# A change to a kernel

A Trainium2 kernel in raw Bass. Each change is traced through the code before it is run; then its result is given, and at the end why.

## The inputs

From the reference program:

~~~python
kernel_name = 'mk_adj_preln_d4_adj_r2_7f5823'
~~~

The reference program's inputs, by name, type and shape:

~~~text
x: float32 [4096, 128]
adj: float32 [4096, 4096]
L0_gnn_weight: float32 [128, 128]
L0_gnn_bias: float32 [128]
L1_gnn_beta: float32 [1]
L2_gnn_W: float32 [128, 128]
L2_gnn_b: float32 [128]
L3_gnn_kernels: float32 [2, 128, 64]
L3_gnn_att_kernels: float32 [2, 128]
~~~

## The kernel

This version passes the check below. Parts that the changes do not touch are left out, as marked.

~~~python
from contextlib import ExitStack
import concourse.bass as bass
from concourse import mybir
P = 128
F = 128
N = 4096
T = N // P
HEADS = 2
FH = F // HEADS
NB = 512
J = N // NB
GRID = P // HEADS
CHUNK = 4
CHUNKS = T // CHUNK
KEEP = 32
KEY0 = 134 * P
GATHERS = 4
SAFE = 80.0
LN_EPS = 1e-5
COS_EPS = 1e-7
TINY = 1e-18
F32_MIN = -3.4028234663852886e38
ALU = mybir.AluOpType
ACT = mybir.ActivationFunctionType
# ... lines 25 to 30 left out
AX_X = mybir.AxisListType.X
RMAX = bass.bass_isa.ReduceOp.max
RADD = bass.bass_isa.ReduceOp.add
class Tally:
    def __init__(self, sem):
        self.sem, self.n = sem, 0
    def up(self, ins):
        ins.then_inc(self.sem, 1)
        self.n = self.n + 1
        return ins
    def wait(self, eng):
        eng.wait_ge(self.sem, self.n)
class looped:
    def __init__(self, eng, count, *tallies):
        self.eng, self.count, self.tallies = eng, count, tallies
    def __enter__(self):
        self.cm = self.eng.Fori(0, self.count)
        i = self.cm.__enter__()
        self.base = [t.n for t, _ in self.tallies]
        for (t, per), b in zip(self.tallies, self.base):
            t.n = i * per + b
        return i
    def __exit__(self, *exc):
        r = self.cm.__exit__(*exc)
        for (t, per), b in zip(self.tallies, self.base):
            t.n = b + self.count * per
        return r
def build(nc, x, adj_t, w0, b0, beta, w2t, b2, k3, att, out):
    with ExitStack() as ctx:
        def sb(name, shape, dt):
            return ctx.enter_context(nc.sbuf_tensor(name, shape, dt))
        sems = {}
        def sem(name):
            if name not in sems:
                sems[name] = ctx.enter_context(nc.semaphore(name))
            return sems[name]
        rows_dram = nc.dram_tensor("score_rows", (3, HEADS, N), F32).ap()
        list_dram = nc.dram_tensor("dense_rows", (2 * N, 1), I32).ap()
        table = nc.dram_tensor("v_table", (N + 1, F), F32).ap()
        deg_dram = nc.dram_tensor("deg_rows", (N,), F32).ap()
        adj8 = sb("adj8", [P, T, N], FP8)
        ONE8 = 56.0
        adj_u8 = adj8[:].bitcast(U8)
        arena = sb("arena", [P, 73984 // 4], F32)
        def view(at, nbytes, dt):
            v = arena[:, at // 4:(at + nbytes) // 4]
            return v if dt == F32 else v.bitcast(dt)
        SPLIT_W = 3 * F + 2
        CP_W = HEADS * (FH + 1)
# ... lines 80 to 83 left out
        STAGES, TQ, NQ = 4, 4, 256
        stage = view(49408, 16384, F32).rearrange("p (s t n) -> p s t n", s=STAGES, n=NQ)
        key_diag = view(41088, 8192, BF16).rearrange("p (t k) -> p t k", k=P)
# ... lines 87 to 103 left out
        xr = view(0, 16384, F32).rearrange("p (i f) -> p i f", f=F)
        ht = view(16384, 16384, F32)
# ... lines 106 to 110 left out
        inv_bc = view(49408, 16384, F32)
        work = view(65792, 8192, F32).rearrange("p (b c) -> p b c", c=NB)
# ... lines 113 to 117 left out
        ident = sb("ident", [P, P], F32)
        ident_bf = sb("ident_bf", [P, P], BF16)
        ones = sb("ones", [P, P], F32)
        w0s = sb("w0s", [P, F], F32)
        w2s = sb("w2s", [P, F], F32)
        b0s = sb("b0s", [P, F], F32)
        b2s = sb("b2s", [P, F], F32)
        k3s = sb("k3s", [P, F + 2], F32)
        small = sb("small", [P, 512], F32)
        stats = small[:, 0:192].rearrange("p (i c) -> p i c", c=6)
        mv = small[:, 192:256].rearrange("p (i c) -> p i c", c=2)
        rstd = small[:, 256:288]
        degs = small[:, 288:320]
        degp = small[:, 320:352]
        none = small[:, 352:384]
        normp = small[:, 384:416]
        neg_eps_inv = normp
        misc = small[:, 416:512]
        eps_col = misc[:, 0:1]
        beta_col = misc[:, 1:2]
        nbeta = misc[:, 2:3]
        rowmax = misc[:, 3:4]
        rinv = misc[:, 4:8]
        zero_col = misc[:, 8:9]
        rowmax2 = misc[:, 27:28]
        trange = misc[:, 9:17]
# ... lines 144 to 146 left out
        s_col = misc[:, 25:27]
# ... lines 148 to 151 left out
        key_col = misc[:, 28:29]
# ... lines 153 to 161 left out
        ps = ctx.enter_context(nc.psum_tensor("ps", [P, 8, NB], F32))
        x_rows = x.rearrange("(i q) f -> q i f", q=P)
        out_rows = out.rearrange("(i q) f -> q i f", q=P)
        adj_spread = adj_t.rearrange("(p t) n -> p t n", p=P)
        def spread(a, t, k=1):
            v = a.rearrange("f (p t) -> f t p", t=T)
            if isinstance(t, int) and k == 1:
                return v[:, t, :]
            return v[:, bass.ds(t, k), :].rearrange("f o p -> f (o p)")
        QB = N // NQ
        QT = T // TQ
        HB = 4 * NB
        block = ctx.enter_context(nc.Block())
        def wait_reg(eng, s, value):
            eng.wait_ge(s, value)
            eng.sem_inc(sem("waits_passed"), 1)
        def tile(a, i):
            return a[:, bass.ds(i, 1), :].rearrange("p o f -> p (o f)")
        def col(a, i):
            return a[:, bass.ds(i, 1)]
        def blk(a, j, w=NB):
            return a[:, bass.ds(j * w, w)]
        @block.sync
        def _(sp):
            sp.dma_start(x0, x_rows).then_inc(sem("x0_in"), 16)
            for dst, src in ((w0s[:], w0), (w2s[:], w2t),
                             (k3s[:, 0:F].rearrange("p (h f) -> p h f", h=HEADS), k3.rearrange("h d f -> d h f")),
                             (b0s[:], b0.partition_broadcast(P)), (b2s[:], b2.partition_broadcast(P)),
                             (beta_col, beta.partition_broadcast(P))):
                sp.dma_start(dst, src).then_inc(sem("w_in"), 16)
            with sp.Fori(0, QB) as b:
                for q in range(QT):
                    sp.wait_ge(sem("cast"), b * QT + q + 1)
                    sp.dma_start(stage[:, q % STAGES], adj_spread[:, q * TQ:(q + 1) * TQ, bass.ds(b * NQ, NQ)]
                                 ).then_inc(sem(f"adj_in{q % STAGES}"), 16)
            sp.wait_ge(sem("agg0_used"), 2 + T)
            with nc.allow_non_contiguous_dma(reason="one word per node, once"):
                sp.dma_start(deg_dram.rearrange("(i q) -> q i", q=P), degs).then_inc(sem("deg_out"), 16)
            sp.wait_ge(sem("deg_out"), 16)
            sp.dma_start(degp, deg_dram.rearrange("(p t) -> p t", p=P)).then_inc(sem("deg_in"), 16)
            for u in range(2):
                sp.wait_ge(sem(f"v_stored{u}"), 16 * (T // 2))
            sp.wait_ge(sem("key_ps"), CHUNKS * T)
            sp.dma_start(tp, table[0:N].rearrange("(p t) f -> p t f", p=P)).then_inc(sem("tp_in"), 16)
            sp.wait_ge(sem("row_put"), 16 * T)
            sp.dma_start(rows_list, list_dram[0:N].rearrange("n o -> o n")).then_inc(sem("rows_in"), 16)
            sp.wait_ge(sem("pooled"), 1)
            sp.dma_start(xr, x_rows).then_inc(sem("xr_in"), 16)
            sp.wait_ge(sem("x2"), 1)
            sp.dma_start(work[:, 0, 0:HEADS * F], att.rearrange("h f -> (h f)").partition_broadcast(P)
                         ).then_inc(sem("att_in"), 16)
            sp.wait_ge(sem("rowt"), 1)
            sp.dma_start(rows_dram[0:2].rearrange("r h (i q) -> (r h i) q", q=P), rowt[:, 0, :]
                         ).then_inc(sem("rows_out"), 16)
            sp.dma_start(rows_dram[2].rearrange("h (i q) -> (h i) q", q=P), rowt[2 * T:P, 1, :]
                         ).then_inc(sem("rows_out"), 16)
            sp.wait_ge(sem("rows_out"), 32)
            with sp.Fori(0, J // 2) as j2:
                for u in range(2):
                    sp.wait_ge(sem("x3b"), j2 * 2 + u + 1)
                    sp.dma_start(rows[:, u].rearrange("p r h n -> p (r h) n"),
                                 rows_dram.rearrange("r h n -> (r h) n")[:, bass.ds((j2 * 2 + u) * NB, NB)]
                                 .partition_broadcast(P)).then_inc(sem(f"rows_in{u}"), 16)
            sp.wait_ge(sem("x3"), 1)
            sp.dma_start(out_rows, xr).then_inc(sem("out_stored"), 16)
            sp.wait_ge(sem("out_stored"), 16)
        def dve_front(dve, c, tag, src, ring):
            c.wait(dve)
            for i in range(T):
                c.up(nc.vector.bn_stats(stats[:, i, :], src[:, i, :]))
            c.wait(dve)
            for i in range(T):
                c.up(nc.vector.bn_aggr(mv[:, i, :], stats[:, i, :]))
            c.wait(dve)
            nc.vector.memset(eps_col, LN_EPS).then_inc(sem("var" + tag), 1)
            dve.wait_ge(sem("std" + tag), 1)
            c.up(nc.vector.reciprocal(rstd, rstd))
            c.wait(dve)
            with dve.Fori(0, J // 2) as g2:
                for u in range(2):
                    dve.wait_ge(sem("yt" + tag), g2 * 2 + u + 1)
                    for k in range(4):
                        i = g2 * 8 + u * 4 + k
                        ins = nc.vector.tensor_scalar(ring[:, u, k * F:(k + 1) * F], tile(src, i),
                                                      tile(mv, i)[:, 0:1], col(rstd, i), ALU.subtract, ALU.mult)
                    ins.then_inc(sem("y" + tag), 1)
        def pe_front(pe, tag, ring):
            pe.sem_inc(sem("yt" + tag), 2)
            with pe.Fori(0, J // 2) as g2:
                for u in range(2):
                    pe.wait_ge(sem("y" + tag), g2 * 2 + u + 1)
                    pe.wait_ge(sem("ht" + tag), g2 * 2 + u + 1)
                    for k in range(4):
                        ins = nc.tensor.transpose(ps[:, u, k * F:(k + 1) * F], ring[:, u, k * F:(k + 1) * F], ident[:])
                    ins.then_inc(sem("yt" + tag), 1)
        def act_front(act, tag, dst):
            act.sem_inc(sem("ht" + tag), 2)
            act.wait_ge(sem("var" + tag), 1)
            nc.scalar.activation(rstd, mv[:, :, 1], ACT.Sqrt, bias=eps_col).then_inc(sem("std" + tag), 1)
            with act.Fori(0, J // 2) as g2:
                for u in range(2):
                    act.wait_ge(sem("yt" + tag), g2 * 2 + u + 3)
                    nc.scalar.activation(blk(dst, g2 * 2 + u), ps[:, u, :], ACT.Relu).then_inc(sem("ht" + tag), 1)
        def pe_features(pe, tag, h, w):
            pe.wait_ge(sem("ht" + tag), 2 + J)
            for g2 in range(J // 2):
                for u in range(2):
                    pe.wait_ge(sem("g_read" + tag), g2 * 2 + u + 1)
                    for k in range(4):
                        ins = nc.tensor.matmul(ps[:, 2 + u, k * F:(k + 1) * F], spread(h, g2 * 8 + u * 4 + k), w,
                                               start=True, stop=True)
                    ins.then_inc(sem("g" + tag), 1)
        def act_features(act, tag, ring, dst):
            with act.Fori(0, J // 2) as g2:
                for u in range(2):
                    act.wait_ge(sem("g_read" + tag), g2 * 2 + u + 3)
                    nc.scalar.activation(dst[:, bass.ds(g2 * 8 + u * 4, 4), 0:F],
                                         ring[:, u].rearrange("p (k f) -> p k f", f=F), ACT.Copy
                                         ).then_inc(sem("part1" + tag), 1)
        def dve_features(dve, c, tag, ring, dst, scale):
            dve.sem_inc(sem("g_read" + tag), 2)
            dve.wait_ge(sem("y" + tag), J)
            c.up(nc.vector.memset(dst[:, :, 3 * F], 1.0))
            with looped(dve, J // 2, (c, 6)) as g2:
                for u in range(2):
                    t0 = g2 * 8 + u * 4
                    dve.wait_ge(sem("g" + tag), g2 * 2 + u + 1)
                    for k in range(4):
                        o, i = ring[:, u, k * F:(k + 1) * F], ps[:, 2 + u, k * F:(k + 1) * F]
                        if scale is None:
                            ins = nc.vector.tensor_copy(o, i)
                        else:
                            ins = nc.vector.tensor_scalar(o, i, col(scale, t0 + k), None, ALU.mult)
                    ins.then_inc(sem("g_read" + tag), 1)
                    r = ring[:, u].rearrange("p (k f) -> p k f", f=F)
                    d = [dst[:, bass.ds(t0, 4), s * F:(s + 1) * F] for s in range(3)]
                    dve.wait_ge(sem("part1" + tag), g2 * 2 + u + 1)
                    c.up(nc.vector.tensor_tensor(r, r, d[0], ALU.subtract))
                    c.wait(dve)
                    c.up(nc.vector.tensor_copy(d[1], r))
                    c.wait(dve)
                    c.up(nc.vector.tensor_tensor(d[2], r, d[1], ALU.subtract))
            c.wait(dve)
            nc.vector.memset(zero_col, 0.0).then_inc(sem("split" + tag), 1)
        def pe_aggregate(pe, i, u, tag, src, width, credit_wait):
            pe.wait_ge(sem("agg" + tag + "_used"), credit_wait)
            for t in range(T):
                ins = nc.tensor.matmul(ps[:, u, 0:width], adj8[:, t, i * P:(i + 1) * P], src[:, t, 0:width],
                                       start=(t == 0), stop=(t == T - 1))
            ins.then_inc(sem("agg" + tag), 1)
        @block.gpsimd
        def _(pool):
            nc.gpsimd.memset(ident[:], 0.0).then_inc(sem("id0"), 1)
            nc.gpsimd.memset(ones[:], 1.0).then_inc(sem("id0"), 1)
            nc.gpsimd.iota(grid[:], [[1, GRID]], base=0, channel_multiplier=0,
                           allow_small_or_imprecise_dtypes=True).then_inc(sem("id0"), 1)
            pool.wait_ge(sem("id0"), 3)
            nc.gpsimd.affine_select(out=ident[:], in_=ident[:], compare_op=ALU.not_equal, fill=1.0, base=0,
                                    pattern=[[-1, P]], channel_multiplier=1).then_inc(sem("ident"), 1)
            nc.gpsimd.iota(key_col, [[0, 1]], base=P, channel_multiplier=1,
                           allow_small_or_imprecise_dtypes=True).then_inc(sem("key_col"), 1)
            pool.wait_ge(sem("key_col"), 1)
            pool.wait_ge(sem("ident"), 1)
            pool.wait_ge(sem("split0"), 1)
            for t in range(T):
                ins = nc.gpsimd.tensor_scalar(key_diag[:, t, :], ident[:], key_col, float(2 ** t), ALU.mult, ALU.mult)
            ins.then_inc(sem("key_diag"), 1)
            with pool.Fori(0, T // 2) as b:
                for u in range(2):
                    pool.wait_ge(sem("v"), b * 2 + u + 1)
                    pool.dma_start(table[bass.ds((b * 2 + u) * P, P), :], vring[:, u, :]
                                   ).then_inc(sem(f"v_stored{u}"), 16)
            pool.wait_ge(sem("agg0"), T)
            nc.gpsimd.memset(tri, 0.0).then_inc(sem("tri0"), 1)
            pool.wait_ge(sem("tri0"), 1)
            pool.dma_start(table[N:N + 1, :], tri[0:1, :]).then_inc(sem("zero_row"), 16)
# ... lines 338 to 340 left out
            nc.gpsimd.affine_select(out=tri, in_=tri, compare_op=ALU.is_ge, fill=1.0, base=0,
                                    pattern=[[-1, P]], channel_multiplier=1).then_inc(sem("tri"), 1)
            nc.gpsimd.iota(ids, [[P, T]], base=0, channel_multiplier=1).then_inc(sem("ids"), 1)
            pool.wait_ge(sem("flag"), 1)
            nc.gpsimd.partition_all_reduce(tile_max[:, 0, :], seen, P, RMAX).then_inc(sem("tile_max"), 1)
            nc.gpsimd.partition_all_reduce(tile_max[:, 1, :], flag, P, RADD).then_inc(sem("tile_max"), 1)
            pool.wait_ge(sem("ids"), 1)
            pool.wait_ge(sem("pos"), 1)
            for i in range(T):
                pool.indirect_dma_start(list_dram, bass.IndirectOffsetOnAxis(pos[:, i:i + 1].bitcast(U32), 0),
                                        ids[:, i:i + 1], None).then_inc(sem("row_put"), 16)
            for u in range(2):
                pool.wait_ge(sem(f"v_stored{u}"), 16 * (T // 2))
            with pool.Fori(0, T) as i:
                turns = pool.value_load(control[0:1, 0, bass.ds(i, 1)], min_val=1, max_val=KEEP // GATHERS)
# ... lines 356 to 360 left out
                        pool.wait_ge(sem("used"), turn * GATHERS + half * h + h)
                        nc.gpsimd.tensor_copy(index_now[:, half * h:(half + 1) * h],
                                              index[:, bass.ds(i, 1), bass.ds(k * GATHERS + half * h, h)].rearrange(
                                                  "p o k -> p (o k)")).then_inc(sem("index_now"), 1)
                        wait_reg(pool, sem("index_now"), turn * 2 + half + 1)
                        for s in range(half * h, (half + 1) * h):
                            pool.indirect_dma_start(gathered[:, s, :], None, table,
                                                    bass.IndirectOffsetOnAxis(index_now[:, s:s + 1].bitcast(U32), 0)
                                                    ).then_inc(sem(f"gathered{s}"), 16)
            pool.wait_ge(sem("unit"), J)
            for j in range(J):
                for t in range(T):
                    pool.wait_ge(sem("pv1"), j * T + t + 1)
                    nc.gpsimd.tensor_scalar(work[:, t % 4, :], inv_bc[:, j * NB:(j + 1) * NB], neg_eps_inv[:, t:t + 1], 1.0,
                                            ALU.mult, ALU.add).then_inc(sem("den1"), 1)
            pool.wait_ge(sem("trange"), 1)
            nc.gpsimd.partition_all_reduce(trange[:, 4:8], trange[:, 0:4], P, RMAX).then_inc(sem("trange_all"), 1)
            def masks(bounded):
                for g in range(J * T):
                    for h in range(HEADS):
                        w = work3[:, g % 4, h, :]
                        pool.wait_ge(sem(f"exp3_{h}"), g + 1)
                        if bounded:
                            nc.gpsimd.tensor_scalar(w, w, 2.0, 0.0, ALU.min, ALU.max).then_inc(sem("bound3"), 1)
                            pool.wait_ge(sem("bound3"), g * HEADS + h + 1)
                        nc.gpsimd.tensor_tensor(w, w, adj8[:, g % T, g // T * NB:(g // T + 1) * NB], ALU.mult
                                                ).then_inc(sem(f"prob3_{h}"), 1)
            pool.wait_ge(sem("wide"), 1)
            is_wide = pool.value_load(wide[0:1, :], min_val=0, max_val=1)
            with pool.If(is_wide > 0):
                masks(True)
            with pool.If(is_wide < 1):
                masks(False)
        @block.scalar
        def _(act):
            act_front(act, "0", ht0)
            act_features(act, "0", ring0, gs)
            act.sem_inc(sem("cast"), STAGES)
            with act.Fori(0, QB) as b:
                for q in range(QT):
                    act.wait_ge(sem(f"adj_in{q % STAGES}"), b * (16 * (QT // STAGES)) + 16 * (q // STAGES) + 16)
                    nc.scalar.activation(adj_u8[:, q * TQ:(q + 1) * TQ, bass.ds(b * NQ, NQ)], stage[:, q % STAGES],
                                         ACT.Copy, scale=ONE8).then_inc(sem("cast"), 1)
            act.sem_inc(sem("vt"), 2)
            with act.Fori(0, J // 2) as g2:
                for u in range(2):
                    act.wait_ge(sem("vt_ps"), g2 * 2 + u + 1)
                    nc.scalar.activation(blk(vt, g2 * 2 + u), ps[:, u, :], ACT.Copy).then_inc(sem("vt"), 1)
            act.wait_ge(sem("rows_in"), 16)
            act.wait_ge(sem("control"), 1)
            count = act.value_load(control[0:1, 2, T - 1:T], min_val=0, max_val=N)
            with act.If(count > 0):
                with act.Fori(0, count) as r:
                    n = act.value_load(rows_list[:, bass.ds(r, 1)], min_val=0, max_val=N - 1)
                    act.wait_ge(sem("mask"), r * 2 + 2)
                    nc.scalar.activation(column[:], adj_u8[:, :, bass.ds(n, 1)].rearrange("p t o -> p (t o)"),
                                         ACT.Copy, scale=1.0 / ONE8).then_inc(sem("column"), 1)
            act_front(act, "1", ht)
            act.sem_inc(sem("hp"), 2)
            with act.Fori(0, J // 2) as g2:
                for u in range(2):
                    act.wait_ge(sem("hp_ps"), g2 * 2 + u + 1)
                    nc.scalar.activation(hp[:, bass.ds(g2 * 8 + u * 4, 4), 0:F],
                                         ps[:, 2 + u].rearrange("p (k f) -> p k f", f=F), ACT.Copy
                                         ).then_inc(sem("hp"), 1)
            act.wait_ge(sem("sumsq"), 1)
            nc.scalar.activation(normp, normp, ACT.Sqrt).then_inc(sem("normp"), 1)
            act.sem_inc(sem("sumsq_bc"), 2)
            with act.Fori(0, J // 2) as g2:
                for u in range(2):
                    act.wait_ge(sem("sumsq_bc"), g2 * 2 + u + 1)
                    nc.scalar.activation(work[:, u, :], blk(ht, g2 * 2 + u), ACT.Square).then_inc(sem("sq"), 1)
                    act.wait_ge(sem("sumsq_bc"), g2 * 2 + u + 3)
                    nc.scalar.activation(blk(inv_bc, g2 * 2 + u), ps[:, u, :], ACT.Sqrt).then_inc(sem("norm_bc"), 1)
            nc.scalar.preload_act_table(ACT.Exp)
            act.wait_ge(sem("beta"), 1)
            with act.Fori(0, J) as j:
                with act.Fori(0, T // 4) as tt:
                    for u in range(4):
                        act.wait_ge(sem("cos1"), j * T + tt * 4 + u + 5)
                        nc.scalar.activation(work[:, u, :], work[:, u, :], ACT.Exp, bias=nbeta, scale=beta_col
                                             ).then_inc(sem("exp1"), 1)
            act_front(act, "2", ht)
            act.wait_ge(sem("deg1"), 1)
            nc.scalar.activation(degs, degs, ACT.Sqrt).then_inc(sem("deg_sqrt"), 1)
            nc.scalar.activation(degp, degp, ACT.Sqrt).then_inc(sem("deg_sqrt"), 1)
            act_features(act, "2", work, gs2)
            act_front(act, "3", ht)
# ... lines 449 to 466 left out
            def ez(j, b, t, u):
                act.wait_ge(sem("pv3"), j * T + t + 1)
                for h in range(HEADS):
                    ins = nc.scalar.activation(work3[:, u, h, :], rows[:, b, 0, h, :], ACT.Exp,
                                               bias=tile(tneigh, t)[:, h:h + 1])
                ins.then_inc(sem("ez3"), 1)
            def weights(j, t, u):
                for h in range(HEADS):
                    act.wait_ge(sem(f"score3_{h}"), j * T + t + 1)
                    nc.scalar.activation(work3[:, u, h, :], work3[:, u, h, :], ACT.Exp
                                         ).then_inc(sem(f"exp3_{h}"), 1)
            def rows_ready(j, b):
                act.wait_ge(sem(f"rows_in{b}"), (j - b) * 8 + 16)
# ... lines 480 to 501 left out
        def _(pe):
            pe.wait_ge(sem("ident"), 1)
# ... lines 504 to 506 left out
            pe.wait_ge(sem("split0"), 1)
            def aggregate0(i, t0, t1):
                if t0 == 0:
                    if i % (NQ // P) == 0:
                        pe.wait_ge(sem("cast"), i // (NQ // P) * QT + STAGES + QT)
                    pe.wait_ge(sem("agg0_used"), i + 1)
                for t in range(t0, t1):
                    ins = nc.tensor.matmul(ps[:, i % 2, 0:3 * F + 1], adj8[:, t, i * P:(i + 1) * P], gs[:, t, 0:3 * F + 1],
                                           start=(t == 0), stop=(t == T - 1))
                if t1 == T:
                    ins.then_inc(sem("agg0"), 1)
            aggregate0(0, 0, T)
            pe.wait_ge(sem("key_diag"), 1)
            for i in range(T):
                for k in range(CHUNKS):
# ... lines 522 to 531 left out
            pe.wait_ge(sem("flag"), 1)
            nc.tensor.matmul(ps[:, 2, 0:T], tri, flag, start=True, stop=True).then_inc(sem("rank"), 1)
            pe.wait_ge(sem("tp_in"), 16)
            pe.wait_ge(sem("agg0_used"), 2 + T)
            for g2 in range(J // 2):
                for u in range(2):
# ... lines 538 to 563 left out
                    ins.then_inc(sem("pooled_ps"), 1)
            pe_front(pe, "1", work)
            pe.wait_ge(sem("ht1"), 2 + J)
            for g2 in range(J // 2):
                for u in range(2):
                    pe.wait_ge(sem("hp"), g2 * 2 + u + 1)
                    for k in range(4):
                        ins = nc.tensor.transpose(ps[:, 2 + u, k * F:(k + 1) * F], spread(ht, g2 * 8 + u * 4 + k), ident[:])
                    ins.then_inc(sem("hp_ps"), 1)
            with pe.Fori(0, J // 2) as g2:
                for u in range(2):
                    pe.wait_ge(sem("sq"), g2 * 2 + u + 1)
                    nc.tensor.matmul(ps[:, u, :], ones[:], work[:, u, :], start=True, stop=True
                                     ).then_inc(sem("sumsq_bc"), 1)
            pe.wait_ge(sem("unit"), J)
            pe.wait_ge(sem("hp"), 2 + J)
            pe.sem_inc(sem("pv1"), 4)
            def dots(j, t, u, g):
                pe.wait_ge(sem("cos1"), g + 1)
                nc.tensor.matmul(ps[:, u, :], spread(ht, t), blk(ht, j), start=True, stop=True).then_inc(sem("dot1"), 1)
            def weigh(t, u, g, first, last):
                pe.wait_ge(sem("prob1"), g + 1)
                for s in range(4):
                    ins = nc.tensor.matmul(ps[:, 4 + s, 0:F + 1], work[:, u, s * P:(s + 1) * P], tile(hp, t)[:, 0:F + 1],
                                           start=first, stop=last)
                ins.then_inc(sem("pv1"), 1)
            def block1(j, last_block):
                pe.wait_ge(sem("x1b"), j + 1)
                for t in range(T):
                    weigh(t, t % 4, j * T + t, t == 0, t == T - 1)
                    if t + 4 < T:
                        dots(j, t + 4, t % 4, j * T + t + 4)
                    elif not last_block:
                        dots(j + 1, t + 4 - T, t % 4, j * T + t + 4)
# ... lines 598 to 609 left out
            pe.wait_ge(sem("ht3"), 2 + J)
            pe.wait_ge(sem("att"), 1)
            for g2 in range(T // 4):
                for u in range(2):
# ... lines 614 to 639 left out
            def weigh3(j, b, t, u, first, last):
                for h in range(HEADS):
                    pe.wait_ge(sem(f"prob3_{h}"), j * T + t + 1)
                    for s in range(4):
                        ins = nc.tensor.matmul(ps[:, 4 * b + s, h * CP_W:(h + 1) * CP_W],
                                               work3[:, u, h, s * P:(s + 1) * P],
                                               cp[:, bass.ds(t, 1), :, :].rearrange("p o h f -> p (o h f)"),
                                               start=(first and h == 0), stop=(last and h == 1), skip_group_check=True)
                ins.then_inc(sem("pv3"), 1)
# ... lines 649 to 659 left out
        @block.vector
        def _(dve):
            c = Tally(sem("dve_chain"))
            c.up(nc.vector.memset(zero_col, 0.0))
            dve.wait_ge(sem("ident"), 1)
            c.up(nc.vector.tensor_copy(ident_bf[:], ident[:]))
            dve.wait_ge(sem("x0_in"), 16)
            dve_front(dve, c, "0", x0, ring0)
            dve_features(dve, c, "0", ring0, gs, None)
            dve.wait_ge(sem("w_in"), 16 * 6)
            dve.sem_inc(sem("agg0_used"), 2)
            m = Tally(sem("match_chain"))
            def add0(i, u, stored):
                v = vring[:, u, :]
                dve.wait_ge(sem("agg0"), i + 1)
                if stored is not None:
                    dve.wait_ge(sem(f"v_stored{u}"), stored)
                c.up(nc.vector.tensor_reduce(v, ps[:, u, 0:3 * F].rearrange("p (s f) -> p f s", s=3), AX_X, ALU.add))
                nc.vector.tensor_copy(col(degs, i), ps[:, u, 3 * F:3 * F + 1]).then_inc(sem("agg0_used"), 1)
                yield
                c.wait(dve)
                c.up(nc.vector.tensor_tensor(v, v, b0s[:], ALU.add))
                yield
                c.wait(dve)
                nc.vector.tensor_scalar(v, v, 0.0, None, ALU.max).then_inc(sem("v"), 1)
                yield
            def keep(i, u, k):
                if k == 0:
                    wait_reg(dve, sem("ranked"), i * CHUNKS + CHUNKS)
                if k == 2 * (KEEP // 8) - 1:
                    m.wait(dve)
                    m.up(nc.vector.tensor_copy(tile(keys, i), best))
                    return
                if k or not isinstance(i, int) or i:
                    wait_reg(dve, m.sem, m.n)
                eight = best[:, k // 2 * 8:(k // 2 + 1) * 8]
                if k % 2 == 0:
                    m.up(nc.vector.max(eight, slots[:, u, :]))
                else:
                    m.up(nc.vector.match_replace(slots[:, u, :], eight, slots[:, u, :], 0.0))
            def rank0(i, u, stored, first=False):
                adds = add0(i, u, stored)
                for k in range(CHUNKS):
                    wait_reg(dve, sem("key_ps"), i * CHUNKS + k + 1)
                    nc.vector.max(slots[:, u, k * 8:(k + 1) * 8], ps[:, 4 + k % 4, :]).then_inc(sem("ranked"), 1)
                    if not first:
                        keep(i - 1, 1 - u, k)
                    if 2 <= k < 5:
                        next(adds)
            rank0(0, 0, None, True)
            rank0(1, 1, None)
            with looped(dve, T // 2 - 1, (c, 4), (m, 4 * (KEEP // 8))) as b:
                rank0(b * 2 + 2, 0, b * 16 + 16)
                rank0(b * 2 + 3, 1, b * 16 + 16)
            for k in range(2 * (KEEP // 8)):
                keep(T - 1, 1, k)
            m.wait(dve)
            dve.wait_ge(sem("agg0_used"), 2 + T)
            c.up(nc.vector.tensor_scalar(none, degs, 0.0, F32_MIN, ALU.is_equal, ALU.mult))
            allk = keys.rearrange("p i k -> p (i k)")
# ... lines 720 to 785 left out
            def dense_half(r, half):
                if half:
                    dve.wait_ge(sem("mask_used"), r * 2 + 3)
                wait_reg(dve, sem("mask"), r * 2 + half + 3)
                nc.vector.tensor_tensor_reduce(junk, vt[:, half * HB:(half + 1) * HB],
                                               ps[:, 4 * half:4 * half + 4, :].rearrange("p b n -> p (b n)"), 1.0,
                                               rowmax if half else 0.0, ALU.mult, ALU.max,
                                               rowmax2 if half else rowmax).then_inc(sem("mask_used"), 1)
                if half:
                    n = dve.value_load(rows_list[:, bass.ds(r, 1)], min_val=0, max_val=N - 1)
                    dve.wait_ge(sem("mask_used"), r * 2 + 4)
                    nc.vector.tensor_copy(col(dt_, n), rowmax2).then_inc(sem("row_max"), 1)
            with dve.Fori(0, T) as i:
                turns = dve.value_load(control[0:1, 0, bass.ds(i, 1)], min_val=1, max_val=KEEP // GATHERS)
# ... lines 800 to 814 left out
            with dve.If(dense * 2 > every):
                with dve.If((every & 1) > 0):
                    dense_half(every >> 1, 1)
                with dve.Fori((every + 1) >> 1, dense) as r:
                    dense_half(r, 0)
                    dense_half(r, 1)
            nc.vector.memset(zero_col, 0.0).then_inc(sem("pooled"), 1)
            dve.wait_ge(sem("xr_in"), 16)
            dve.sem_inc(sem("x0"), 2)
            with dve.Fori(0, J // 2) as g2:
                for u in range(2):
                    dve.wait_ge(sem("pooled_ps"), g2 * 2 + u + 1)
                    four = pooled[:, bass.ds(g2 * 8 + u * 4, 4), :].rearrange("p k f -> p (k f)")
                    nc.vector.tensor_tensor(four, four, ps[:, u, :], ALU.max).then_inc(sem("x0"), 1)
                    dve.wait_ge(sem("x0"), g2 * 2 + u + 3)
                    for k in range(4):
# ... lines 831 to 842 left out
            c.wait(dve)
            nc.vector.memset(zero_col, 0.0).then_inc(sem("sumsq"), 1)
            c.up(nc.vector.tensor_scalar(nbeta, beta_col, -1.0, None, ALU.mult))
            c.wait(dve)
            nc.vector.tensor_tensor(nbeta, nbeta, beta_col, ALU.min).then_inc(sem("beta"), 1)
            dve.wait_ge(sem("normp"), 1)
            c.up(nc.vector.tensor_scalar(normp, normp, TINY, None, ALU.max))
            c.wait(dve)
            c.up(nc.vector.reciprocal(normp, normp))
            c.wait(dve)
            c.up(nc.vector.tensor_scalar(neg_eps_inv, normp, -COS_EPS, None, ALU.mult))
            with looped(dve, J, (c, 2)) as j:
                dve.wait_ge(sem("norm_bc"), j + 1)
                r = blk(inv_bc, j)
                c.up(nc.vector.tensor_scalar(r, r, TINY, None, ALU.max))
                wait_reg(dve, c.sem, c.n)
                c.up(nc.vector.reciprocal(r, r))
                c.wait(dve)
                nc.vector.tensor_tensor(blk(ht, j), blk(ht, j), r, ALU.mult).then_inc(sem("unit"), 1)
            dve.sem_inc(sem("cos1"), 4)
            dve.sem_inc(sem("x1b"), 1)
            with looped(dve, J, (c, 1)) as j:
                with dve.Fori(0, T // 4) as tt:
                    def cosines(u):
                        g = j * T + tt * 4 + u
                        w = work[:, u, :]
                        dve.wait_ge(sem("den1"), g + 1)
                        dve.wait_ge(sem("dot1"), g + 1)
                        nc.vector.tensor_tensor(w, w, ps[:, u, :], ALU.mult).then_inc(sem("cos1"), 1)
                    def masked(u):
                        w = work[:, u, :]
                        dve.wait_ge(sem("exp1"), j * T + tt * 4 + u + 1)
                        nc.vector.tensor_tensor(w, w, adj_u8[:, bass.ds(tt * 4 + u, 1), bass.ds(j * NB, NB)].rearrange(
                            "p o n -> p (o n)"), ALU.mult).then_inc(sem("prob1"), 1)
                    cosines(0)
                    cosines(1)
# ... lines 879 to 887 left out
                for s in range(4):
                    ins = nc.vector.scalar_tensor_tensor(tile(xr, j * 4 + s), ps[:, 4 + s, 0:F], rinv[:, s:s + 1],
                                                         tile(xr, j * 4 + s), ALU.mult, ALU.add)
                ins.then_inc(sem("x1b"), 1)
            dve.wait_ge(sem("x1b"), 1 + J)
            dve.wait_ge(sem("deg_in"), 16)
            for d in (degs, degp):
                c.up(nc.vector.tensor_scalar(d, d, 1.0, 1e-12, ALU.add, ALU.max))
            c.wait(dve)
            nc.vector.memset(zero_col, 0.0).then_inc(sem("deg1"), 1)
            dve_front(dve, c, "2", xr, work)
            dve.wait_ge(sem("deg_sqrt"), 2)
            for d in (degs, degp):
                c.up(nc.vector.reciprocal(d, d))
            c.wait(dve)
            for t in range(T):
                d = spread(adj8[:, t, :], t)
                c.up(nc.vector.tensor_tensor(d, d, ident[:], ALU.add, saturate=False))
            dve_features(dve, c, "2", work, gs2, degp)
            dve.sem_inc(sem("agg2_used"), 2)
            with looped(dve, T // 2, (c, 4)) as b:
                for u in range(2):
                    i = b * 2 + u
                    a = work[:, u, 0:F]
                    dve.wait_ge(sem("agg2"), i + 1)
                    nc.vector.tensor_reduce(a, ps[:, u, 0:3 * F].rearrange("p (s f) -> p f s", s=3), AX_X, ALU.add
                                            ).then_inc(sem("agg2_used"), 1)
                    dve.wait_ge(sem("agg2_used"), i + 3)
                    c.up(nc.vector.scalar_tensor_tensor(a, a, col(degs, i), b2s[:], ALU.mult, ALU.add))
                    c.wait(dve)
                    c.up(nc.vector.scalar_tensor_tensor(tile(xr, i), a, 0.0, tile(xr, i), ALU.max, ALU.add))
            c.wait(dve)
            nc.vector.memset(zero_col, 0.0).then_inc(sem("x2"), 1)
            for t in range(T):
                d = spread(adj8[:, t, :], t)
                c.up(nc.vector.tensor_tensor(d, d, ident[:], ALU.subtract, saturate=False))
            dve.wait_ge(sem("att_in"), 16)
            for h in range(HEADS):
                for which, dst in ((0, s_col[:, h:h + 1]), (1, k3s[:, F + h:F + h + 1])):
                    c.wait(dve)
                    c.up(nc.vector.tensor_tensor_reduce(work[:, 1, 0:FH], k3s[:, h * FH:(h + 1) * FH],
                                                        work[:, 0, h * F + which * FH:h * F + (which + 1) * FH],
                                                        1.0, 0.0, ALU.mult, ALU.add, dst))
            c.wait(dve)
            c.wait(dve)
            nc.vector.memset(zero_col, 0.0).then_inc(sem("att"), 1)
            dve_front(dve, c, "3", xr, work)
            dve.wait_ge(sem("cp"), 2 + T // 2)
            c.up(nc.vector.memset(cp[:, :, :, FH], 1.0))
            tv = tneigh.rearrange("p t h -> p h t")
            c.up(nc.vector.tensor_reduce(trange[:, 0:2], tv, AX_X, ALU.max))
            c.up(nc.vector.tensor_reduce(trange[:, 2:4], tv, AX_X, ALU.min))
            c.wait(dve)
            nc.vector.tensor_scalar(trange[:, 2:4], trange[:, 2:4], -1.0, None, ALU.mult).then_inc(sem("trange"), 1)
            dve.wait_ge(sem("trange_all"), 1)
            c.up(nc.vector.tensor_tensor(tstep, trange[:, 4:6], trange[:, 6:8], ALU.add))
# ... lines 944 to 946 left out
            c.wait(dve)
            nc.vector.tensor_scalar(wide, range_max, SAFE, None, ALU.is_gt).then_inc(sem("wide"), 1)
            c.up(nc.vector.tensor_scalar(tstep, tstep, 1.0 / GRID, None, ALU.mult))
            c.wait(dve)
# ... lines 951 to 958 left out
            c.wait(dve)
            nc.vector.memset(zero_col, 0.0).then_inc(sem("ind"), 1)
            for g in range(J):
                dve.wait_ge(sem("cnt"), g + 1)
# ... lines 963 to 965 left out
                nc.vector.tensor_reduce(steps[:, 4 * g:4 * g + 4, :], reach.rearrange("p (i h k) -> p i h k", i=4, h=HEADS),
                                        AX_X, ALU.add).then_inc(sem("reach"), 1)
                dve.wait_ge(sem("reach"), g + 1)
            dve.wait_ge(sem("s_ps"), 1)
# ... lines 970 to 982 left out
            c.wait(dve)
            nc.vector.tensor_scalar(m_row, m_row, 1.0, None, ALU.add).then_inc(sem("cols"), 1)
            dve.sem_inc(sem("x3b"), 2)
            def scores(j, b, t, u):
                dve.wait_ge(sem("ez3"), j * T + t + 1)
                nc.vector.scalar_tensor_tensor(work3[:, u], work3[:, u], 1.0, rows[:, b, 2], ALU.min, ALU.subtract
                                               ).then_inc(sem("low3"), 1)
                wait_reg(dve, sem("low3"), j * T + t + 1)
                for h in range(HEADS):
                    w = work3[:, u, h, :]
                    nc.vector.scalar_tensor_tensor(w, rows[:, b, 1, h, :], tile(tneigh, t)[:, h:h + 1], w,
                                                   ALU.add, ALU.max).then_inc(sem(f"score3_{h}"), 1)
# ... lines 995 to 1008 left out
            def block3(j, b, first):
                for u in range(4):
                    scores(j, b, u, u)
                if not first:
                    finish(j - 1, 1 - b)
                with dve.Fori(1, T // 4) as tt:
                    for u in range(4):
                        scores(j, b, tt * 4 + u, u)
# ... lines 1017 to 1024 left out
def kernel(**inputs):
# ... lines 1026 to 1042 left out
    args = [nc.dram_tensor(n, a.shape, _mybir.dt.from_np(a.dtype), kind="ExternalInput").ap()
            for n, a in arrays.items()]
    out = nc.dram_tensor("out_0", (4096, 128), _mybir.dt.float32, kind="ExternalOutput").ap()
# ... lines 1046 to 1049 left out
~~~

## The check

Each version is built for the chip and then run in the instruction-level simulator with its race detector on. The run must end, and the outputs must be finite and agree with the reference within bounds. A version can fail by a data race, a semaphore race, a deadlock, NaN or inf, wrong values, a read of memory that it has not written, or a refusal by the build. The simulator fills memory that was never written with NaN and refuses most reads of bytes that still belong to an earlier tile. The race detector takes semaphore waits and drains, with what follows from them, as order. Queue order serves between TensorE's matmuls and transposes, except in the row-tile case below; on another engine it does not order a compute instruction's write after an earlier compute instruction's read, whatever the distance. It also counts as data races, when nothing orders them, two engines on one PSUM bank and 32-partition quadrant, reads included; two matmuls from different row tiles of one tiling mode into one bank and quadrant; and two Pool instructions in which different Q7 cores both read or both write the same 16 partitions, the cores being counted from each operand's start partition. A wait on an engine's compute instruction covers its earlier compute instructions. Most reads of SBUF or PSUM bytes last written under another tensor's name are refused, padding included.

## Change 1, to the kernel above

~~~diff
--- before.py
+++ after.py
@@ -131,7 +131,7 @@
         degp = small[:, 320:352]
         none = small[:, 352:384]
         normp = small[:, 384:416]
-        neg_eps_inv = normp
+        neg_eps_inv = rstd
         misc = small[:, 416:512]
         eps_col = misc[:, 0:1]
         beta_col = misc[:, 1:2]
@@ -168,6 +168,8 @@
             if isinstance(t, int) and k == 1:
                 return v[:, t, :]
             return v[:, bass.ds(t, k), :].rearrange("f o p -> f (o p)")
+        def spread4(a, g):
+            return a.rearrange("f (p t) -> f t p", t=T)[:, bass.ds(g * 4, 4), :]
         QB = N // NQ
         QT = T // TQ
         HB = 4 * NB
@@ -207,8 +209,8 @@
             sp.dma_start(rows_list, list_dram[0:N].rearrange("n o -> o n")).then_inc(sem("rows_in"), 16)
             sp.wait_ge(sem("pooled"), 1)
             sp.dma_start(xr, x_rows).then_inc(sem("xr_in"), 16)
-            sp.wait_ge(sem("x2"), 1)
-            sp.dma_start(work[:, 0, 0:HEADS * F], att.rearrange("h f -> (h f)").partition_broadcast(P)
+            sp.wait_ge(sem("x1b"), 1 + J)
+            sp.dma_start(work[:, 2, 0:HEADS * F], att.rearrange("h f -> (h f)").partition_broadcast(P)
                          ).then_inc(sem("att_in"), 16)
             sp.wait_ge(sem("rowt"), 1)
             sp.dma_start(rows_dram[0:2].rearrange("r h (i q) -> (r h i) q", q=P), rowt[:, 0, :]
@@ -320,12 +322,6 @@
                                     pattern=[[-1, P]], channel_multiplier=1).then_inc(sem("ident"), 1)
             nc.gpsimd.iota(key_col, [[0, 1]], base=P, channel_multiplier=1,
                            allow_small_or_imprecise_dtypes=True).then_inc(sem("key_col"), 1)
-            pool.wait_ge(sem("key_col"), 1)
-            pool.wait_ge(sem("ident"), 1)
-            pool.wait_ge(sem("split0"), 1)
-            for t in range(T):
-                ins = nc.gpsimd.tensor_scalar(key_diag[:, t, :], ident[:], key_col, float(2 ** t), ALU.mult, ALU.mult)
-            ins.then_inc(sem("key_diag"), 1)
             with pool.Fori(0, T // 2) as b:
                 for u in range(2):
                     pool.wait_ge(sem("v"), b * 2 + u + 1)
@@ -367,7 +363,8 @@
                             pool.indirect_dma_start(gathered[:, s, :], None, table,
                                                     bass.IndirectOffsetOnAxis(index_now[:, s:s + 1].bitcast(U32), 0)
                                                     ).then_inc(sem(f"gathered{s}"), 16)
-            pool.wait_ge(sem("unit"), J)
+            pool.wait_ge(sem("inv_bc"), 2 + J)
+            pool.wait_ge(sem("neg_eps_inv"), 1)
             for j in range(J):
                 for t in range(T):
                     pool.wait_ge(sem("pv1"), j * T + t + 1)
@@ -393,10 +390,14 @@
                 masks(False)
         @block.scalar
         def _(act):
+            act.sem_inc(sem("cast"), STAGES)
+            for q in range(QT):
+                act.wait_ge(sem(f"adj_in{q % STAGES}"), 16 * (q // STAGES) + 16)
+                nc.scalar.activation(adj_u8[:, q * TQ:(q + 1) * TQ, 0:NQ], stage[:, q % STAGES],
+                                     ACT.Copy, scale=ONE8).then_inc(sem("cast"), 1)
             act_front(act, "0", ht0)
             act_features(act, "0", ring0, gs)
-            act.sem_inc(sem("cast"), STAGES)
-            with act.Fori(0, QB) as b:
+            with act.Fori(1, QB) as b:
                 for q in range(QT):
                     act.wait_ge(sem(f"adj_in{q % STAGES}"), b * (16 * (QT // STAGES)) + 16 * (q // STAGES) + 16)
                     nc.scalar.activation(adj_u8[:, q * TQ:(q + 1) * TQ, bass.ds(b * NQ, NQ)], stage[:, q % STAGES],
@@ -425,13 +426,12 @@
                                          ).then_inc(sem("hp"), 1)
             act.wait_ge(sem("sumsq"), 1)
             nc.scalar.activation(normp, normp, ACT.Sqrt).then_inc(sem("normp"), 1)
-            act.sem_inc(sem("sumsq_bc"), 2)
+            act.sem_inc(sem("inv_bc"), 2)
             with act.Fori(0, J // 2) as g2:
                 for u in range(2):
-                    act.wait_ge(sem("sumsq_bc"), g2 * 2 + u + 1)
-                    nc.scalar.activation(work[:, u, :], blk(ht, g2 * 2 + u), ACT.Square).then_inc(sem("sq"), 1)
-                    act.wait_ge(sem("sumsq_bc"), g2 * 2 + u + 3)
-                    nc.scalar.activation(blk(inv_bc, g2 * 2 + u), ps[:, u, :], ACT.Sqrt).then_inc(sem("norm_bc"), 1)
+                    act.wait_ge(sem("inv_ps"), g2 * 2 + u + 1)
+                    nc.scalar.activation(spread4(inv_bc, g2 * 2 + u), ps[:, u, :].rearrange("p (k q) -> p k q", k=4),
+                                         ACT.Copy).then_inc(sem("inv_bc"), 1)
             nc.scalar.preload_act_table(ACT.Exp)
             act.wait_ge(sem("beta"), 1)
             with act.Fori(0, J) as j:
@@ -570,12 +570,16 @@
                     for k in range(4):
                         ins = nc.tensor.transpose(ps[:, 2 + u, k * F:(k + 1) * F], spread(ht, g2 * 8 + u * 4 + k), ident[:])
                     ins.then_inc(sem("hp_ps"), 1)
-            with pe.Fori(0, J // 2) as g2:
-                for u in range(2):
-                    pe.wait_ge(sem("sq"), g2 * 2 + u + 1)
-                    nc.tensor.matmul(ps[:, u, :], ones[:], work[:, u, :], start=True, stop=True
-                                     ).then_inc(sem("sumsq_bc"), 1)
-            pe.wait_ge(sem("unit"), J)
+            pe.wait_ge(sem("inv"), 1)
+            for g in range(J):
+                pe.wait_ge(sem("inv_bc"), g + 1)
+                pe.wait_ge(sem("unit"), g + 1)
+                for k in range(4):
+                    ins = nc.tensor.matmul(ps[:, g % 2, k * P:(k + 1) * P],
+                                           normp[:, g * 4 + k:g * 4 + k + 1].to_broadcast([P, P]), ident[:],
+                                           start=True, stop=True)
+                ins.then_inc(sem("inv_ps"), 1)
+            pe.wait_ge(sem("unit"), 2 + J)
             pe.wait_ge(sem("hp"), 2 + J)
             pe.sem_inc(sem("pv1"), 4)
             def dots(j, t, u, g):
@@ -666,23 +670,28 @@
             dve.wait_ge(sem("x0_in"), 16)
             dve_front(dve, c, "0", x0, ring0)
             dve_features(dve, c, "0", ring0, gs, None)
+            dve.wait_ge(sem("key_col"), 1)
+            dve.wait_ge(sem("split0"), 1)
+            for t in range(T):
+                ins = nc.vector.tensor_scalar(key_diag[:, t, :], ident[:], key_col, float(2 ** t), ALU.mult, ALU.mult)
+            ins.then_inc(sem("key_diag"), 1)
             dve.wait_ge(sem("w_in"), 16 * 6)
             dve.sem_inc(sem("agg0_used"), 2)
             m = Tally(sem("match_chain"))
-            def add0(i, u, stored):
+            def add0(i, u, stored, step):
                 v = vring[:, u, :]
-                dve.wait_ge(sem("agg0"), i + 1)
-                if stored is not None:
-                    dve.wait_ge(sem(f"v_stored{u}"), stored)
-                c.up(nc.vector.tensor_reduce(v, ps[:, u, 0:3 * F].rearrange("p (s f) -> p f s", s=3), AX_X, ALU.add))
-                nc.vector.tensor_copy(col(degs, i), ps[:, u, 3 * F:3 * F + 1]).then_inc(sem("agg0_used"), 1)
-                yield
-                c.wait(dve)
-                c.up(nc.vector.tensor_tensor(v, v, b0s[:], ALU.add))
-                yield
-                c.wait(dve)
-                nc.vector.tensor_scalar(v, v, 0.0, None, ALU.max).then_inc(sem("v"), 1)
-                yield
+                if step == 0:
+                    dve.wait_ge(sem("agg0"), i + 1)
+                    if stored is not None:
+                        dve.wait_ge(sem(f"v_stored{u}"), stored)
+                    c.up(nc.vector.tensor_reduce(v, ps[:, u, 0:3 * F].rearrange("p (s f) -> p f s", s=3), AX_X, ALU.add))
+                    nc.vector.tensor_copy(col(degs, i), ps[:, u, 3 * F:3 * F + 1]).then_inc(sem("agg0_used"), 1)
+                elif step == 1:
+                    c.wait(dve)
+                    c.up(nc.vector.tensor_tensor(v, v, b0s[:], ALU.add))
+                else:
+                    c.wait(dve)
+                    nc.vector.tensor_scalar(v, v, 0.0, None, ALU.max).then_inc(sem("v"), 1)
             def keep(i, u, k):
                 if k == 0:
                     wait_reg(dve, sem("ranked"), i * CHUNKS + CHUNKS)
@@ -698,14 +707,13 @@
                 else:
                     m.up(nc.vector.match_replace(slots[:, u, :], eight, slots[:, u, :], 0.0))
             def rank0(i, u, stored, first=False):
-                adds = add0(i, u, stored)
                 for k in range(CHUNKS):
                     wait_reg(dve, sem("key_ps"), i * CHUNKS + k + 1)
                     nc.vector.max(slots[:, u, k * 8:(k + 1) * 8], ps[:, 4 + k % 4, :]).then_inc(sem("ranked"), 1)
                     if not first:
                         keep(i - 1, 1 - u, k)
                     if 2 <= k < 5:
-                        next(adds)
+                        add0(i, u, stored, k - 2)
             rank0(0, 0, None, True)
             rank0(1, 1, None)
             with looped(dve, T // 2 - 1, (c, 4), (m, 4 * (KEEP // 8))) as b:
@@ -850,15 +858,15 @@
             c.wait(dve)
             c.up(nc.vector.reciprocal(normp, normp))
             c.wait(dve)
-            c.up(nc.vector.tensor_scalar(neg_eps_inv, normp, -COS_EPS, None, ALU.mult))
-            with looped(dve, J, (c, 2)) as j:
-                dve.wait_ge(sem("norm_bc"), j + 1)
-                r = blk(inv_bc, j)
-                c.up(nc.vector.tensor_scalar(r, r, TINY, None, ALU.max))
-                wait_reg(dve, c.sem, c.n)
-                c.up(nc.vector.reciprocal(r, r))
-                c.wait(dve)
-                nc.vector.tensor_tensor(blk(ht, j), blk(ht, j), r, ALU.mult).then_inc(sem("unit"), 1)
+            dve.sem_inc(sem("unit"), 2)
+            nc.vector.tensor_scalar(neg_eps_inv, normp, -COS_EPS, None, ALU.mult).then_inc(sem("neg_eps_inv"), 1)
+            nc.vector.memset(zero_col, 0.0).then_inc(sem("inv"), 1)
+            with dve.Fori(0, J // 2) as g2:
+                for u in range(2):
+                    dve.wait_ge(sem("inv_ps"), g2 * 2 + u + 1)
+                    four = spread4(ht, g2 * 2 + u)
+                    nc.vector.tensor_tensor(four, four, ps[:, u, :].rearrange("p (k q) -> p k q", k=4), ALU.mult
+                                            ).then_inc(sem("unit"), 1)
             dve.sem_inc(sem("cos1"), 4)
             dve.sem_inc(sem("x1b"), 1)
             with looped(dve, J, (c, 1)) as j:
@@ -904,6 +912,15 @@
                 d = spread(adj8[:, t, :], t)
                 c.up(nc.vector.tensor_tensor(d, d, ident[:], ALU.add, saturate=False))
             dve_features(dve, c, "2", work, gs2, degp)
+            dve.wait_ge(sem("att_in"), 16)
+            for h in range(HEADS):
+                for which, dst in ((0, s_col[:, h:h + 1]), (1, k3s[:, F + h:F + h + 1])):
+                    c.wait(dve)
+                    c.up(nc.vector.tensor_tensor_reduce(work[:, 3, 0:FH], k3s[:, h * FH:(h + 1) * FH],
+                                                        work[:, 2, h * F + which * FH:h * F + (which + 1) * FH],
+                                                        1.0, 0.0, ALU.mult, ALU.add, dst))
+            c.wait(dve)
+            nc.vector.memset(zero_col, 0.0).then_inc(sem("att"), 1)
             dve.sem_inc(sem("agg2_used"), 2)
             with looped(dve, T // 2, (c, 4)) as b:
                 for u in range(2):
@@ -918,20 +935,10 @@
                     c.up(nc.vector.scalar_tensor_tensor(tile(xr, i), a, 0.0, tile(xr, i), ALU.max, ALU.add))
             c.wait(dve)
             nc.vector.memset(zero_col, 0.0).then_inc(sem("x2"), 1)
+            dve_front(dve, c, "3", xr, work)
             for t in range(T):
                 d = spread(adj8[:, t, :], t)
                 c.up(nc.vector.tensor_tensor(d, d, ident[:], ALU.subtract, saturate=False))
-            dve.wait_ge(sem("att_in"), 16)
-            for h in range(HEADS):
-                for which, dst in ((0, s_col[:, h:h + 1]), (1, k3s[:, F + h:F + h + 1])):
-                    c.wait(dve)
-                    c.up(nc.vector.tensor_tensor_reduce(work[:, 1, 0:FH], k3s[:, h * FH:(h + 1) * FH],
-                                                        work[:, 0, h * F + which * FH:h * F + (which + 1) * FH],
-                                                        1.0, 0.0, ALU.mult, ALU.add, dst))
-            c.wait(dve)
-            c.wait(dve)
-            nc.vector.memset(zero_col, 0.0).then_inc(sem("att"), 1)
-            dve_front(dve, c, "3", xr, work)
             dve.wait_ge(sem("cp"), 2 + T // 2)
             c.up(nc.vector.memset(cp[:, :, :, FH], 1.0))
             tv = tneigh.rearrange("p t h -> p h t")
~~~

### Trace

1. The hunks, in order.
 - `neg_eps_inv` becomes `rstd` (small 256:288) instead of `normp`.
 - `spread4(a, g)` is new: columns p*32 + 4g + k, as [f, 4, 128].
 - SP loads `att` into `work[:, 2]` after `x1b` reaches 1+J, formerly `work[:, 0]` after `x2`.
 - The `key_diag` product moves from Pool to VectorE.
 - Pool waits on `inv_bc` and `neg_eps_inv` in place of `unit`.
 - ScalarE casts the b=0 adjacency blocks before front 0, and the loop starts at 1.
 - The Square/Sqrt broadcast loop on ScalarE becomes a Copy of `ps[:, u]` into `inv_bc`.
 - TensorE uses `normp` broadcast against `ident`, into banks 0 and 1, signalling `inv_ps`.
 - VectorE multiplies `ht` directly by `ps[:, u]`, signalling `unit`; the `inv_bc` reciprocals go.
 - `add0` loses its generator form.
 - The attention reductions move before aggregation 2, and front 3 moves ahead of the diagonal subtraction.

2. `neg_eps_inv = rstd`. Does the write collide with front 1's readers of `rstd`? VectorE waits `normp`, which ScalarE raises after `hp_ps`. TensorE raises that after `ht1`, which follows `y1`, so front 1's reads are complete. Front 2 overwrites `rstd` only after `var2`. That is behind the last `x1b`, hence behind every `den1` that `cosines` waited for. Pool's own `wait_ge(sem("neg_eps_inv"), 1)` covers the first read. Closed.

3. The early cast. Credits are 4 and QT is 8. SP waits `cast` >= 1..4 for q=0..3 and passes on the credit; q=4 needs 5, met by the first cast. For b=1, q=0 SP needs 9, and 4+8 = 12 is available. ScalarE at q=4 waits `adj_in0` >= 32, the second load of slot 0. At b=1, q=0 it waits 1*32+16 = 48, the third. The counts agree and there is no cycle, since SP has no wait on front 0 between them. Stage (49408 to 65792) is now loaded while front 0 runs. Where `x0`, `ht0`, `ring0` and `gs` lie is in left-out lines, so aliasing there cannot be settled. The printed `key_diag` range, 41088 to 49280, does not meet stage.

4. `key_diag` on VectorE. It waits `key_col` and `split0`, and `ident` was waited for at the start of the VectorE block. The scalar is a [P,1] fp32 pointer with an fp32 immediate, which is legal. `key_diag` is raised by the last of the products; a wait on an engine's compute instruction covers its earlier compute instructions. TensorE needs `agg0_used` for `aggregate0(0)`, and that credit follows the products without any dependence on TensorE. No cycle.

5. `add0`. Steps 0, 1, 2 run at k=2, 3, 4, as the generator did. Two `c` increments per call give 4 per loop trip, matching `(c, 4)`. Closed.

6. The new norm values. With lhsT = `normp[:, c]` broadcast, out[m, q] = sum over p of normp[p, c] * ident[p, q] = normp[q, c]. For g=0, k=1 that is column 1, the inverse norm of node q*32+1, provided `normp` follows the `hp` order that `spread` makes. `spread4(ht, 0)` at k=1 addresses column q*32+1, which agrees. At g=7, k=3 the column is 31 on both sides. The values and shapes fit, and TINY was applied to `normp` beforehand. `normp` is final at `c.wait(dve)` before `inv`.

7. Credits for banks 0 and 1. TensorE at g waits `inv_bc` >= g+1 and `unit` >= g+1, both starting at 2. At g=0 and 1 it passes on credit. At g=2 it needs 3 from each, meaning both the ScalarE and the VectorE read of bank 0 at g=0 are done. At g=7 it needs 8, meaning both reads at g=5. So writer against readers is ordered.

8. Are the two readers ordered against each other? ScalarE runs `act.wait_ge(sem("inv_ps"), g2 * 2 + u + 1)` and then reads `ps[:, u, :]` into `inv_bc`. VectorE runs `dve.wait_ge(sem("inv_ps"), g2 * 2 + u + 1)` and then reads `ps[:, u, :]` as the second factor for `ht`. For g=0 both wait for `inv_ps` >= 1 and both read bank 0 over all 128 partitions. ScalarE does not wait on `unit`, and VectorE does not wait on `inv_bc`.

9. Could an older wait give that order indirectly? For g=2, TensorE's write needs `unit` >= 3 and `inv_bc` >= 3, which orders only the earlier trip's reads before the next write. It then releases both engines through the same `inv_ps` >= 3. At g=7 both are released by `inv_ps` >= 8. The reads of one trip stay unordered on every trip. The Trainium skill's PSUM page states that ScalarE and VectorE reads of one bank and quadrant collide, read against read included, whether or not the bytes are the same. The check counts exactly that as a data race. By contrast `act_features` avoids it, since it waits `g_read` + 3, after VectorE's read of the bank. This loop has no such wait.

10. The remaining places. `att` lands in `work[:, 2]` after `x1b` 1+J, so `weigh`'s reads of slot 2 are done; front 2, feature ring 2 and aggregation 2 use slots 0 and 1 only. The scratch `work[:, 3]` is likewise free, and `c.wait` stands between the reductions. The diagonal subtraction after front 3 follows every `agg2`, and the later `c.wait` before `wide` puts it ahead of Pool's masks. `pe.wait_ge(sem("unit"), 2 + J)` matches credit 2 plus 8. No further fault shows.

11. Weighing. The sharing of banks 0 and 1 by ScalarE and VectorE has no ordering on any schedule, and a detector working from waits would report it regardless of timing. The unseen arena layout is the only other open place, and a fault there would most likely also be a race. The forecast is a data race, met first at g=0 of the `inv_ps` loop.

Verdict before the run: it fails with a data race (chance of passing: 4 in 100).

### Result

The version failed with a data race.

~~~text
PsumBankConflict: PSUM bank conflict (core 0): DVE READ(ps) and the earlier Activation READ(ps) both use PSUM bank 0, partitions 0-31, and nothing orders them: the earlier instruction is Activation instruction #243 and engine DVE is only synchronized with Activation instructions through #242.
Prior Instruction I-4342 : ACT Activation out=[dt.float32@arena_set:R[Activation_tmp_4340][[18496, 128], [1, 4], [32, 128]]] in=[dt.float32@ps_set:[[4096, 128], [1, 512]], 0, 1, 0] func=ActivationFunctionType.Copy  update:S[inv_bc]++1
Current Instruction I-12761 : DVE TensorTensor out=[dt.float32@arena_set:R[DVE_tmp_12768][[18496, 128], [1, 4], [32, 128]]] in=[dt.float32@arena_set:R[DVE_tmp_12768][[18496, 128], [1, 4], [32, 128]], dt.float32@ps_set:[[4096, 128], [1, 512]]] op=AluOpType.mult  update:S[unit]++1
~~~

## Trying a fix

Steps 8 and 9 found this: DVE TensorTensor I-12761 and Activation I-4342 both read bank 0, partitions 0-31, and DVE is synchronized only through Activation #242, not #243. VectorE must wait for the same trip's `inv_bc`; `unit` then also covers ScalarE's last reads before `dots`.

~~~diff
--- before.py
+++ after.py
@@ -865,4 +865,5 @@
                 for u in range(2):
                     dve.wait_ge(sem("inv_ps"), g2 * 2 + u + 1)
+                    dve.wait_ge(sem("inv_bc"), g2 * 2 + u + 3)
                     four = spread4(ht, g2 * 2 + u)
                     nc.vector.tensor_tensor(four, four, ps[:, u, :].rearrange("p (k q) -> p k q", k=4), ALU.mult
~~~

`inv_bc` starts at 2, so g + 3 means copy g is complete. ScalarE's copy needs only `inv_ps`, so no cycle arises. The final `unit` of 2 + J now implies `inv_bc` of 2 + J, which closes a second gap: `dots` writes banks 0 and 1 while TensorE itself waited only for copy 5. What remains is the code after this loop, which the stopped run may not have reached: the moved attention reductions, front 3 and left-out aliases. Passing is likely. Chance of passing: 85 in 100.

The patched version passed the check.

The run confirms that the added wait removes the reported conflict; the patched version was not run on a chip. The patch cures the fault and keeps the direct PSUM read, giving up only the overlap of one trip's copy and multiply. "VectorE must wait" is too strong: ScalarE waiting for `unit` would order this pair too. The second gap, before `dots`, rests on left-out lines 598 to 609 and no run showed it.

## Why change 1 failed

Two engines' reads of one PSUM bank and quadrant need an order of their own; waits before TensorE's next write give none. The rule comes from the PSUM page of the Trainium skill, so on a chip the two reads can return wrong data where they overlap. Before the change ScalarE alone read these banks in this loop: VectorE waited for `norm_bc` and worked on `inv_bc`.

The trace in hindsight. The forecast of the trace was right. Step 8 decided it, and step 9 rightly showed that TensorE's waits order only earlier trips' reads against the next write.

One aside in step 9 is false: "`act_features` avoids it, since it waits `g_read` + 3, after VectorE's read of the bank". There ScalarE reads `ring[:, u]`, not PSUM, so that loop has no second reader of the bank. The wait orders ScalarE's read after VectorE's write of the ring.

Step 10 looked at `pe.wait_ge(sem("unit"), 2 + J)` only as a count. In the failing version that wait covers VectorE's reads and not ScalarE's last two, copies 6 and 7, so `dots` was likely open to a further conflict on banks 0 and 1. The lines that issue the first `dots` are left out.

The recounts in steps 3, 5 and 7 hold: 32 and 48 for `adj_in0`, 4 increments per trip, and 8 at g=7. The message names the bank but not the trip; that it was g=0, as step 11 has it, is likely but not shown.

Step 3 left the arena layout open because its lines are left out. The patched version keeps the early cast and the moved `att` load, and passes the check with them.

To carry over. When a second engine is changed to read a PSUM result directly, check that its read and the first engine's read of that bank and quadrant are ordered by a wait. Waits that guard the next TensorE write do not order two readers released by one semaphore. Check too that the first write after the loop waits for the last reads of both.
